# A change to a kernel

A Trainium2 kernel in raw Bass. Each change is traced through the code before it is run; then its result is given, and at the end why.

## The inputs

From the reference program:

~~~python
kernel_name = 'mk_conv_preact_d2_conv_nchw192_3fbcc0'
~~~

The reference program's inputs, by name, type and shape:

~~~text
x: float32 [64, 192, 56, 56]
L0_conv_z: float32 [1, 32, 55, 55]
L0_conv_W1: float32 [64, 32]
L0_conv_b1: float32 [64]
L0_conv_f1: float32 [1, 64, 1, 1]
L0_conv_W2: float32 [64, 64]
L0_conv_b2: float32 [64]
L0_conv_f2: float32 [1, 64, 1, 1]
L0_conv_W3: float32 [192, 64]
L0_conv_deltas: float32 [1, 192, 1, 1]
L0_conv_shift: float32 [1, 192, 1, 1]
L0_conv_bias: float32 [1, 192, 1, 1]
L0_conv_distance_map: float32 [1, 1, 55, 55]
L1_conv_gq: float32 [192]
L1_conv_gk: float32 [192]
L1_conv_gv: float32 [192]
L1_conv_Wq: float32 [128, 192]
L1_conv_Wk: float32 [128, 192]
L1_conv_Wv: float32 [128, 192]
L1_conv_mem_kv: float32 [2, 4, 4, 32]
L1_conv_Wo: float32 [192, 128]
L1_conv_bo: float32 [192]
L1_conv_Wr: float32 [192, 384]
~~~

## The kernel

This version passes the check below. Parts that the changes do not touch are left out, as marked.

~~~python
from contextlib import ExitStack
import numpy as np
import concourse.bass as bass
from concourse import mybir
ALU = mybir.AluOpType
ACT = mybir.ActivationFunctionType
F32 = mybir.dt.float32
AX = mybir.AxisListType
B, C, H, W = 64, 192, 56, 56
KH = 55
MID = KH // 2
GROUPS, CG = 32, C // 32
FEMB, FORD = 32, 64
L = H + MID
U = L // 2 + 1
NE = 2 * W - 1
HB = B // 2
HALF = 64
KP = HALF + H
EPS = 1e-5
WP = 64
HC = C // 2
A_UNITS = [3, 3, 3, 3, 2, 2]
# ... lines 24 to 29 stand in the diff
    th = 2 * np.pi / L * (np.outer(h, u) % L)
    fwd = np.zeros((KP, 2, 2, U), np.float64)
    inv = np.zeros((2, U, 2, KP), np.float64)
    mean = np.zeros((KP, KP), np.float64)
    weight = np.where(u == 0, 1.0, 2.0) / L
    for p in range(2):
        rows = slice(HALF * p, HALF * p + H)
# ... lines 37 to 40 left out
        mean[rows, rows] = 1.0 / (2 * H)
    tk = 2 * np.pi / L * (np.outer(i - MID, u) % L)
    taps = np.concatenate([np.cos(tk), -np.sin(tk)], axis=1)
    centre = (np.arange(KH) == MID).astype(np.float64)[:, None]
    f = lambda a: np.ascontiguousarray(a, dtype=np.float32)
    return {
# ... lines 47 to 59 stand in the diff
    TWO_PI_HI = 6.28125
# ... lines 61 to 77 stand in the diff
        absd = sb("absd", [KH, C])
        centre = sb("centre", [KH, 1])
# ... lines 80 to 142 stand in the diff
                        n = m * NB + g
                        if n >= 2:
                            pe.wait_ge(dft_re, n - 1)
                            pe.wait_ge(dft_im, n - 1)
                        for j in range(JB):
                            mm = pe.matmul(pf[0:HC, n % 2, 2 * U * j:2 * U * j + 2 * U],
                                           k[:, KH - 1 - (JB * g + j), HC * m:HC * m + HC], taps_dft[:],
                                           start=True, stop=True)
# ... lines 151 to 222 stand in the diff
                    m, g = divmod(n, NB)
# ... lines 224 to 238 stand in the diff
    with ExitStack() as ctx:
# ... lines 240 to 246 stand in the diff
        prod = sb("prod", [2 * W, HB, 2, U])
        prodT = sb("prodT", [2 * U, RING, 2, W])
# ... lines 249 to 256 stand in the diff
        scale = sb("scale", [KP, HB])
        shift = sb("shift", [KP, HB])
        rs = sb("rs", [KP, CI, 2, HB])
# ... lines 260 to 282 stand in the diff
                            .then_inc(x_in[slot], 16)
                def load_toep(par, channel):
                    for p, r, a in ((0, 0, 0), (0, 1, 1), (1, 0, 2), (1, 1, 0)):
                        src = khat[channel, a, 0:W * U]
                        src = bass.AP(tensor=src.tensor, offset=src.offset, ap=[[U, W], [1, W * U]])
                        sp.dma_start(toep[HALF * p:HALF * p + W, par, r, :, :].rearrange("w v u -> w (v u)"), src)\
                            .then_inc(toep_in[par], 16)
                def step(it, n, last):
# ... lines 291 to 294 left out
                    for p in range(2):
                        sp.dma_start(x1[HB * p:HB * p + HB, channel].rearrange("b h w -> h b w"),
                                     x[HALF * p:HALF * p + H, s, c, :, :]).then_inc(stored[n % 2], 16)
                        sp.dma_start(rsum[channel, :, p].rearrange("a h b -> h a b"), rs[HALF * p:HALF * p + H, n])\
                            .then_inc(stored[n % 2], 16)
                    if not last or n + 3 < CI:
                        sp.wait_ge(b_mm, it * NBU + (n + 2) * B_UNITS)
                        load_toep((n + 1) % 2, channel + 3)
# ... lines 303 to 314 stand in the diff
                    with sp.Fori(0, IT - 1) as it:
                        for n in range(CI):
                            step(it, n, False)
                for n in range(CI):
                    step(IT - 1, n, True)
                for s in range(2):
# ... lines 321 to 330 stand in the diff
                    over = lambda a: a[:].rearrange("p (b o) -> p b o", o=1).broadcast_to([KP, HB, W])
                    if c == 0:
                        pool.wait_ge(scaled, 2 * (it * 2 + n // CG + 1))
                    pool.wait_ge(a_mm, it * NA + (n + 1) * len(A_UNITS))
                    nc.gpsimd.tensor_tensor(xn[0:KP, c, :, 0:W], x[0:KP, s, c], over(scale), ALU.mult)\
                        .then_inc(multiplied, 1)
# ... lines 337 to 343 stand in the diff
                    with pool.Fori(0, IT - 1) as it:
                        for n in range(CI):
# ... lines 346 to 349 left out
            def _(pe):
# ... lines 351 to 379 left out
                def turn(it, n, k):
                    unit = n * T_UNITS + k
                    if k == 0:
                        pe.wait_ge(b_act, it * NBU + (n + 1) * B_UNITS + 2)
                    if unit % 2 == 0:
                        pe.wait_ge(t_act, it * (NT // 2) + unit // 2 + 1)
                    else:
                        pe.wait_ge(t_dve, it * (NT // 2) + unit // 2 + 1)
                    for r in range(T_MM):
                        mm = pe.transpose(pt[0:2 * U, unit % 2, 2 * W * r:2 * W * r + 2 * W],
                                          prod[:, T_MM * k + r].rearrange("p a u -> p (a u)"), eye[0:2 * W, 0:2 * W])
                    mm.then_inc(t_mm, 1)
                def inverse(it, n, k):
                    unit = n * D_UNITS + k
                    pe.wait_ge(d_dve, it * ND + unit + 1)
                    pe.wait_ge(t_act, it * (NT // 2) + (n * T_UNITS + 2 * k) // 2 + 2)
                    pe.wait_ge(t_dve, it * (NT // 2) + (n * T_UNITS + 2 * k) // 2 + 2)
                    for r in range(2):
                        mm = pe.matmul(pd[0:KP, unit % 2, 0:D_BQ * W], inv[:, r, :],
                                       prodT[:, D_BQ * k % RING:D_BQ * k % RING + D_BQ, r, :], start=(r == 0), stop=(r == 1))
                    mm.then_inc(d_mm, 1)
# ... lines 401 to 404 left out
                def channels(it, last):
                    for s in range(2):
                        more = not (last and s == 1)
                        for c in range(CG):
                            n = s * CG + c
                            if c == CG - 2 and more:
# ... lines 411 to 430 stand in the diff
                if IT > 1:
# ... lines 432 to 435 left out
            def _(act):
# ... lines 437 to 439 left out
                def forward_out(it, n, units=range(len(A_UNITS))):
                    for k in units:
                        size = A_UNITS[k]
                        unit = n * len(A_UNITS) + k
                        act.wait_ge(a_mm, it * NA + A_FREE + unit + 1)
                        copy_xhat(nc.scalar, 0, unit, k, size).then_inc(a_act, 1)
# ... lines 446 to 463 left out
                def turn_out(it, n, k):
                    unit = n * T_UNITS + k
                    act.wait_ge(t_mm, it * NT + unit + 1)
                    nc.scalar.activation(
                        prodT[:, T_MM * k % RING:T_MM * k % RING + T_MM].rearrange("p b r v -> p (b r v)"),
                        pt[0:2 * U, unit % 2, 0:T_MM * 2 * W], ACT.Copy).then_inc(t_act, 1)
# ... lines 470 to 475 left out
                def channels(it, last):
                    for s in range(2):
                        more = not (last and s == 1)
# ... lines 479 to 490 stand in the diff
                act.sem_inc(b_act, 2)
# ... lines 492 to 499 left out
            def _(dve):
                def bn(slot, images):
                    for b in images:
                        ins = nc.vector.bn_stats(stats[:, b, :], x[0:KP, slot, :, b, :])
                    ins.then_inc(st, 1)
# ... lines 505 to 548 left out
                def turn_out(it, n, k):
                    unit = n * T_UNITS + k
                    dve.wait_ge(t_mm, it * NT + unit + 1)
                    nc.vector.tensor_copy(
                        prodT[:, T_MM * k % RING:T_MM * k % RING + T_MM].rearrange("p b r v -> p (b r v)"),
                        pt[0:2 * U, unit % 2, 0:T_MM * 2 * W]).then_inc(t_dve, 1)
                def inverse_out(it, n, k):
                    s, c = divmod(n, CG)
                    unit = n * D_UNITS + k
                    dve.wait_ge(d_mm, it * ND + unit + 1)
                    rows = x[0:KP, s, c, D_BQ * k:D_BQ * k + D_BQ, :]
                    y = pd[0:KP, unit % 2, 0:D_BQ * W].rearrange("p (b w) -> p b w", w=W)[:, :, ::-1]
                    nc.vector.tensor_tensor(rows, y, rows, ALU.add)\
                        .then_inc(d_dve, 1)
# ... lines 563 to 566 left out
                def square_sums(it, n, k):
                    dve.wait_ge(squared, (it * CI + n) * 2 + k + 1)
                    nc.vector.reduce_sum(rs[:, n, 1, HB // 2 * k:HB // 2 * k + HB // 2], square[:], AX.X)\
                        .then_inc(sq_summed, 1)
                def channels(it, last):
                    for s in range(2):
                        done = it * 2 + s + 1
                        more = not (last and s == 1)
                        for c in range(CG):
                            n = s * CG + c
                            if c in STAT_CH and more:
                                if c == 1:
                                    dve.wait_ge(x_in[1 - s], 32 * CG * (it + 1 + s))
                                bn(1 - s, STAT_CH[c])
                                if c == CG - 3:
# ... lines 582 to 607 stand in the diff
                if IT > 1:
# ... lines 609 to 611 left out
def attention(nc, d, x1, rsum, y, images=B):
    HEADS, DH, NMEM, REP = 4, 32, 4, 160
    HID = HEADS * DH
    SCALE = DH ** -0.5
    PX = 2 * W
    BLOCKS = H * W // PX
    UNITS, UB = BLOCKS // 2, 2
    TERMS = H + W
    KEYS = 68
    MEM = HALF
    FOURS = images // 4
    LAPS = UNITS - 2
    with ExitStack() as ctx:
        sb = lambda n, s: ctx.enter_context(nc.sbuf_tensor("t_" + n, s, F32))
        ps = lambda n, k=1: ctx.enter_context(nc.psum_tensor("t_" + n, [128, k, 512], F32))
        sem = lambda n: ctx.enter_context(nc.semaphore("t_" + n))
# ... lines 628 to 634 left out
        ind = sb("ind", [PX, UB + W])
# ... lines 636 to 640 left out
        stat = sb("stat", [HC, 4, 2, B])
        cols = sb("cols", [HC, 4, 4, 2])
# ... lines 643 to 646 left out
        Q = sb("Q", [HID, 2, W])
        K = sb("K", [HID, 2, HEADS, KEYS])
        E = sb("E", [W, 2, HEADS, KEYS])
# ... lines 650 to 653 left out
        V = sb("V", [KEYS, 2, HID])
        O = Q
# ... lines 656 to 658 left out
        gains = sb("gains", [HC, 3, 2])
# ... lines 660 to 662 left out
        tot = first[:, 1024:1024 + 4 * B].rearrange("p (a m b) -> p a m b", a=2, m=2)
        gmean = first[:, 1280:1280 + HC]
        var = first[:, 1376:1376 + 2 * B].rearrange("p (m b) -> p m b", m=2)
        bo = first[:, 1504:1506]
        wc = sb("wc", [HID, 2, C])
        bias = sb("bias", [HC, 2, 2])
        eye = sb("eye", [128, 128])
# ... lines 670 to 681 stand in the diff
                eng.wait_ge(S[name], value)
# ... lines 683 to 696 left out
        with nc.Block() as block:
            @block.sync
            def _(sp):
# ... lines 700 to 717 stand in the diff
                    sp.dma_start(x[0:HC, k, m], x1[where(four, k), HC * m:HC * m + HC]).then_inc(x_in[k], 16)
                def store(four, k, m):
                    sp.dma_start(y[where(four, k), HC * m:HC * m + HC], x[0:HC, k, m]).then_inc(stored[k][m], 16)
                def leave(four, k):
                    sp.wait_ge(S["added0"], four * 4 + k + 1)
                    store(four, k, 0)
# ... lines 724 to 731 stand in the diff
                    with sp.Fori(0, FOURS - 1) as it:
                        for k in range(4):
                            leave(it, k)
                            for m in range(2):
                                sp.wait_ge(stored[k][m], it * 16 + 16)
# ... lines 737 to 743 left out
            def _(pool):
                pool.sem_inc(S["added"], 2)
                pool.memset(K[:], 0.0).then_inc(S["cleared"], 1)
                pool.memset(ones[:], 1.0).then_inc(S["cleared"], 1)
# ... lines 748 to 755 stand in the diff
                        wait(pool, "term_made", i + 2)
# ... lines 757 to 761 left out
                schedule(pool, step)
# ... lines 763 to 773 stand in the diff
                    for o in range(2):
                        for t in range(2):
                            for m in range(2):
# ... lines 777 to 782 stand in the diff
                    pe.wait_ge(S["k_in"], 16 * 24)
                    pe.wait_ge(S["v_in"], 16 * 2)
# ... lines 785 to 880 left out
                schedule(pe, step)
# ... lines 882 to 894 stand in the diff
                                         pturn[0:PX, u % 2, 0:UB * C], ACT.Copy)
                    if u > 1:
                        wait(act, "turned", n * UNITS + (UNITS + u - 1))
                    elif u == 0:
                        wait(act, "n_sqrt", n + 1)
                    for r in range(UB):
                        ins = nc.scalar.activation(junk[:, u % 2, r], pturn[0:PX, u % 2, C * r:C * r + C], ACT.Square,
                                                   accum_out=n2[:, UB * u + r:UB * u + r + 1])
                    ins.then_inc(S["turned"], 1)
# ... lines 904 to 945 left out
            @block.vector
# ... lines 947 to 966 stand in the diff
                        .then_inc(S["v1"], 1)
                    dve.wait_ge(S["v1"], 1)
                    nc.vector.tensor_tensor(both(stat[:, 3]), both(stat[:, 2]), both(stat[:, 2]), ALU.mult)\
                        .then_inc(S["v2"], 1)
                    dve.wait_ge(S["v2"], 1)
# ... lines 972 to 974 left out
                    nc.vector.tensor_scalar(var, var, 0.0, EPS, ALU.max, ALU.add).then_inc(S["v4"], 1)
# ... lines 976 to 978 left out
                    nc.vector.tensor_scalar(stat[:, 0], stat[:, 3], 1.0 / W, None, ALU.mult).then_inc(S["v6"], 1)
                    nc.vector.tensor_tensor(stat[:, 1], stat[:, 2], stat[:, 3], ALU.mult).then_inc(S["v6"], 1)
# ... lines 981 to 1095 left out
                schedule(dve, step)
def laid_out(a):
# ... lines 1098 to 1111 stand in the diff
    out["Wo"], out["bo"] = halves(t["Wo"]), halves(t["bo"])
    out["WrT"] = halves(t["Wr"].reshape(C, 2, C).transpose(2, 1, 0))
    out["gains"] = halves(np.stack([t["gq"], t["gk"], t["gv"]], axis=1)).transpose(0, 2, 1)
# ... lines 1115 to 1126 stand in the diff
    from concourse.bass_utils import run_bass_kernel_spmd
# ... lines 1128 to 1135 left out
~~~

## The check

Each version is built for the chip and then run in the instruction-level simulator with its race detector on. The run must end, and the outputs must be finite and agree with the reference within bounds. A version can fail by a data race, a semaphore race, a deadlock, NaN or inf, wrong values, a read of memory that it has not written, or a refusal by the build. The simulator fills memory that was never written with NaN and refuses most reads of bytes that still belong to an earlier tile. The race detector takes semaphore waits and drains, with what follows from them, as order. Queue order serves between TensorE's matmuls and transposes, except in the row-tile case below; on another engine it does not order a compute instruction's write after an earlier compute instruction's read, whatever the distance. It also counts as data races, when nothing orders them, two engines on one PSUM bank and 32-partition quadrant, reads included; two matmuls from different row tiles of one tiling mode into one bank and quadrant; and two Pool instructions in which different Q7 cores both read or both write the same 16 partitions, the cores being counted from each operand's start partition. A wait on an engine's compute instruction covers its earlier compute instructions. Most reads of SBUF or PSUM bytes last written under another tensor's name are refused, padding included.

## Change 1, to the kernel above

~~~diff
--- before.py
+++ after.py
@@ -24,6 +24,7 @@
 B_UNITS, B_MM = 6, 7
 T_UNITS, T_MM = 8, 4
 D_UNITS, D_BQ = 4, 8
+MIX = "A0 A1 A2 A3 T0 T1 A4 T2 T3 D0 A5 T4 T5 D1 T6 T7 D2 D3".split()
 assert B_UNITS * B_MM == U and T_UNITS * T_MM == HB and D_UNITS * D_BQ == HB and 2 * sum(A_UNITS) == HB
 def constants():
     h, u, i = np.arange(H), np.arange(U), np.arange(KH)
@@ -47,13 +48,14 @@
         "k_fwd": f(fwd.reshape(KP, 4 * U)), "k_inv": f(inv.reshape(2 * U, 2 * KP)), "k_mean": f(mean),
         "k_gmean": f(np.kron(np.eye(HC // CG), np.full((CG, CG), 1.0 / (CG * H * W)))),
         "k_taps": f(taps), "k_centre": f(centre),
+        "k_ones": f(np.ones((1, 8 * H * W))),
         "k_ind": f(np.hstack([np.kron(np.eye(2), np.ones((W, 1))), np.tile(np.eye(W), (2, 1))])), "k_eye": f(np.eye(128)), "k_eye_2w": f(np.eye(2 * W)),
     }
-def filters(nc, d, khat):
-    NPOS = KH * KH
-    NCH = 7
-    CH = NPOS // 7 + 1
-    chunks = [(a, min(a + CH, NPOS)) for a in range(0, NPOS, CH)]
+def filters(nc, d, khat, shared):
+    JH = MID + 1
+    NPOS = JH * KH
+    NCH, CJ = 4, JH // 4
+    CH = CJ * KH
     PI = float(np.pi)
     INV2PI = float(np.float32(1 / (2 * np.pi)))
     ROUND = float(1.5 * 2 ** 23)
@@ -61,17 +63,21 @@
     TWO_PI_LO = float(np.float32(2 * np.pi - 6.28125))
     PI_IN = 3.1415925
     JB = 5
+    NB = KH // JB
+    LO = W - 1 - MID
+    FIRST = 5
+    assert NCH * CJ == JH and 2 * FORD == 128 and NB * JB == KH
+    x, stats, x_in, spare_clear, st = (shared[n] for n in ("x", "stats", "x_in", "spare_clear", "st"))
     with ExitStack() as ctx:
         sb = lambda n, s: ctx.enter_context(nc.sbuf_tensor("f_" + n, s, F32))
         sem = lambda n: ctx.enter_context(nc.semaphore("f_" + n))
-        z = sb("z", [FEMB, NPOS])
-        arg = sb("arg", [FORD, NPOS])
-        turns = sb("turns", [FORD, NPOS])
-        h1 = sb("h1", [FORD, NPOS])
+        arg = sb("arg", [2 * FORD, NPOS])
+        turns = sb("turns", [2 * FORD, NPOS])
+        h1 = sb("h1", [2 * FORD, NPOS])
         w1T = sb("w1T", [FEMB, FORD])
-        w2T = sb("w2T", [FORD, FORD])
-        w3T = sb("w3T", [FORD, C])
-        vec = sb("vec", [FORD, 4])
+        w2T = sb("w2T", [2 * FORD, FORD])
+        w3T = sb("w3T", [2 * FORD, 2, C])
+        vec = sb("vec", [2 * FORD, 4])
         dist = sb("dist", [KH, KH])
         ndist = sb("ndist", [KH, KH])
         chan = sb("chan", [KH, 3, C])
@@ -80,63 +86,82 @@
         taps_dft = sb("taps", [KH, 2 * U])
         k = sb("k", [KH, KH, C])
         kf = sb("kf", [HC, 3, NE, U])
+        z = kf[0:FEMB].rearrange("p a e u -> p (a e u)")[:, 0:KH * KH]
         pnet = ctx.enter_context(nc.psum_tensor("f_pnet", [128, 2, 512], F32))
         pk = ctx.enter_context(nc.psum_tensor("f_pk", [128, 2, 512], F32))
         pf = ctx.enter_context(nc.psum_tensor("f_pf", [128, 2, 512], F32))
-        loaded, absed = sem("loaded"), sem("absed")
+        net_in, loaded, absed, w3_clear = sem("net_in"), sem("loaded"), sem("absed"), sem("w3_clear")
         net_mm, arg_made, red, sine = sem("net_mm"), sem("arg_made"), sem("red"), sem("sine")
         decayed, shifted, tap_mm, tap_made, biased = sem("decayed"), sem("shifted"), sem("tap_mm"), sem("tap_made"), sem("biased")
         dft_mm, dft_re, dft_im, zeroed, negated = sem("dft_mm"), sem("dft_re"), sem("dft_im"), sem("zeroed"), sem("negated")
-        stored = sem("stored")
-        NB = KH // JB
+        stored = [sem("stored0"), sem("stored1")]
+        NET_LOADS, LOADS = 5 * 16, 8 * 16
+        def pair(g):
+            return k[:, g:g + MID + 1:MID, :] if g < MID else k[:, KH - 1:KH, :]
         with nc.Block() as block:
             @block.sync
             def _(sp):
-                def whole(dst, src):
-                    sp.dma_start(dst, src).then_inc(loaded, 16)
-                whole(z[:], d["z"])
-                whole(w1T[:], d["W1T"])
-                whole(w2T[:], d["W2T"])
-                whole(w3T[:], d["W3T"])
-                for n, name in enumerate(("b1", "f1", "b2", "f2")):
-                    whole(vec[:, n:n + 1], d[name])
-                whole(dist[:], d["distance_map"])
-                for n, name in enumerate(("deltas", "shift", "bias")):
-                    v = d[name]
-                    whole(chan[:, n, :], bass.AP(tensor=v.tensor, offset=v.offset, ap=[[0, KH], [1, C]]))
-                whole(centre[:], d["k_centre"])
-                whole(taps_dft[:], d["k_taps"])
+                def whole(dst, src, s):
+                    sp.dma_start(dst, src).then_inc(s, 16)
+                whole(z, d["z"], net_in)
+                whole(w1T[:], d["W1T"], net_in)
+                for h in range(2):
+                    whole(vec[FORD * h:FORD * h + FORD, :], d["vec"], net_in)
+                whole(w2T[0:FORD, :], d["W2T"], net_in)
+                whole(w2T[FORD:2 * FORD, :], d["W2T"], loaded)
+                whole(dist[:], d["distance_map"], loaded)
+                v = d["chan"]
+                whole(chan[:], bass.AP(tensor=v.tensor, offset=v.offset, ap=[[0, KH], [C, 3], [1, C]]), loaded)
+                whole(centre[:], d["k_centre"], loaded)
+                whole(taps_dft[:], d["k_taps"], loaded)
+                sp.wait_ge(w3_clear, 1)
+                for h in range(2):
+                    whole(w3T[FORD * h:FORD * h + FORD, h, :], d["W3T"], loaded)
+                whole(shared["mean"][:], d["k_mean"], loaded)
+                for s in range(2):
+                    sp.wait_ge(spare_clear, s + 1)
+                    for c in range(CG):
+                        for p in range(2):
+                            sp.dma_start(x[HALF * p:HALF * p + H, s, c, :, :], d["x"][s * CG + c, p])\
+                                .then_inc(x_in[s], 16)
                 for m in range(2):
-                    sp.wait_ge(dft_re, NB * (m + 1))
-                    sp.wait_ge(dft_im, NB * (m + 1))
-                    sp.wait_ge(negated, NB * (m + 1))
-                    sp.wait_ge(zeroed, 2)
-                    sp.dma_start(khat[HC * m:HC * m + HC].rearrange("c a n -> c (a n)"),
-                                 kf[:].rearrange("c a e u -> c (a e u)")).then_inc(stored, 16)
-                sp.wait_ge(stored, 32)
-            LOADS = 14 * 16
+                    for piece, (rows, banks) in enumerate(((slice(0, LO + FIRST * JB), FIRST),
+                                                           (slice(LO + FIRST * JB, NE), NB))):
+                        sp.wait_ge(dft_re, NB * m + banks)
+                        sp.wait_ge(dft_im, NB * m + banks)
+                        sp.wait_ge(negated, NB * m + banks)
+                        sp.wait_ge(zeroed, 2)
+                        dst = khat[HC * m:HC * m + HC].rearrange("c a (e u) -> c a e u", u=U)[:, :, rows, :]
+                        sp.dma_start(dst.rearrange("c a e u -> c a (e u)"),
+                                     kf[:, :, rows, :].rearrange("c a e u -> c a (e u)")).then_inc(stored[piece], 16)
+                for piece in range(2):
+                    sp.wait_ge(stored[piece], 32)
             @block.tensor
             def _(pe):
-                pe.wait_ge(loaded, LOADS)
+                pe.wait_ge(net_in, NET_LOADS)
                 for layer in range(2):
-                    lhs, rhs = ((w1T, z), (w2T, h1))[layer]
                     if layer:
-                        pe.wait_ge(sine, NCH)
-                    for n, (a, b) in enumerate(chunks):
+                        pe.wait_ge(loaded, LOADS)
+                    for n in range(NCH):
                         g = layer * NCH + n
+                        if layer:
+                            pe.wait_ge(sine, n + 1)
                         if g >= 2:
                             pe.wait_ge(arg_made, g - 1)
-                        pe.matmul(pnet[0:FORD, g % 2, 0:b - a], lhs[:], rhs[:, a:b],
-                                  start=True, stop=True).then_inc(net_mm, 1)
+                        for h in range(2):
+                            part = slice(FORD * h, FORD * h + FORD)
+                            if layer:
+                                lhs, rhs = w2T[part, :], h1[part, CH * n:CH * n + CH]
+                            else:
+                                lhs, rhs = w1T[:], z[:, MID * KH * h + CH * n:MID * KH * h + CH * n + CH]
+                            mm = pe.matmul(pnet[part, g % 2, 0:CH], lhs, rhs, start=True, stop=True)
+                        mm.then_inc(net_mm, 1)
                 pe.wait_ge(sine, 2 * NCH)
-                cols = h1[:].rearrange("p (i j) -> p j i", j=KH)
-                for g in range((KH + 1) // 2):
+                for g in range(JH):
                     if g >= 2:
                         pe.wait_ge(tap_made, g - 1)
-                    for j in range(2 * g, min(2 * g + 2, KH)):
-                        mm = pe.matmul(pk[0:KH, g % 2, C * (j % 2):C * (j % 2) + C], cols[:, j, :], w3T[:],
-                                       start=True, stop=True)
-                    mm.then_inc(tap_mm, 1)
+                    pe.matmul(pk[0:KH, g % 2, 0:2 * C], h1[:, KH * g:KH * g + KH],
+                              w3T[:].rearrange("p h c -> p (h c)"), start=True, stop=True).then_inc(tap_mm, 1)
                 pe.wait_ge(biased, 1)
                 for m in range(2):
                     for g in range(NB):
@@ -151,72 +176,79 @@
                         mm.then_inc(dft_mm, 1)
             @block.scalar
             def _(act):
+                for g in range(2 * NCH):
+                    n = g % NCH
+                    act.wait_ge(red, 5 * g + 5)
+                    nc.scalar.activation(h1[:, CH * n:CH * n + CH], arg[:, CH * n:CH * n + CH], ACT.Sin)\
+                        .then_inc(sine, 1)
                 act.wait_ge(loaded, LOADS)
                 nc.scalar.activation(absd[:], chan[:, 0, :], ACT.Abs).then_inc(absed, 1)
                 act.wait_ge(absed, 2)
-                for j in range(KH):
-                    e = nc.scalar.activation(k[:, j, :], absd[:], ACT.Exp, scale=ndist[:, j:j + 1])
-                e.then_inc(decayed, 1)
-                for g in range(2 * NCH):
-                    a, b = chunks[g % NCH]
-                    act.wait_ge(red, 5 * g + 5)
-                    nc.scalar.activation(h1[:, a:b], arg[:, a:b], ACT.Sin).then_inc(sine, 1)
+                for g in range(JH):
+                    for j in ((g, MID + g) if g < MID else (KH - 1,)):
+                        e = nc.scalar.activation(k[:, j, :], absd[:], ACT.Exp, scale=ndist[:, j:j + 1])
+                    e.then_inc(decayed, 1)
                 for n in range(2 * NB):
                     m, g = divmod(n, NB)
                     act.wait_ge(dft_mm, n + 1)
                     if n == 0:
                         act.wait_ge(zeroed, 2)
-                    if n == NB:
-                        act.wait_ge(stored, 16)
+                    if n >= NB:
+                        act.wait_ge(stored[0 if g < FIRST else 1], 16)
                     src = pf[0:HC, n % 2, 0:2 * U * JB].rearrange("p (j r u) -> p r j u", j=JB, r=2)
-                    e0 = W - 1 - MID + JB * g
+                    e0 = LO + JB * g
                     nc.scalar.activation(kf[:, 0, e0:e0 + JB, :], src[:, 0], ACT.Copy).then_inc(dft_re, 1)
                     nc.scalar.activation(kf[:, 1, e0:e0 + JB, :], src[:, 1], ACT.Copy).then_inc(dft_im, 1)
             @block.gpsimd
             def _(pool):
-                lo = W - 1 - MID
-                for a in range(3):
-                    x = pool.memset(kf[:, a, 0:lo, :], 0.0)
-                x.then_inc(zeroed, 1)
-                for a in range(3):
-                    x = pool.memset(kf[:, a, lo + KH:NE, :], 0.0)
-                x.then_inc(zeroed, 1)
+                pool.memset(w3T[:], 0.0).then_inc(w3_clear, 1)
+                pool.wait_ge(w3_clear, 1)
+                for s in range(2):
+                    pool.memset(x[32:64, s], 0.0).then_inc(spare_clear, 1)
+                pool.wait_ge(loaded, LOADS)
+                pool.wait_ge(spare_clear, 2)
+                for g in range(JH):
+                    n = 2 if g < MID else 1
+                    pool.wait_ge(decayed, g + 1)
+                    nc.gpsimd.tensor_tensor(pair(g), pair(g), chan[:, 1:2, :].broadcast_to([KH, n, C]), ALU.add)\
+                        .then_inc(shifted, 1)
+                pool.wait_ge(shifted, JH)
+                for rows in (slice(0, LO), slice(LO + KH, NE)):
+                    for a in range(3):
+                        y = pool.memset(kf[:, a, rows, :], 0.0)
+                    y.then_inc(zeroed, 1)
             @block.vector
             def _(dve):
-                dve.wait_ge(loaded, LOADS)
-                nc.vector.tensor_scalar(ndist[:], dist[:], -1.0, None, ALU.mult).then_inc(absed, 1)
                 for g in range(2 * NCH):
                     layer, n = divmod(g, NCH)
-                    a, b = chunks[n]
-                    x, t = arg[:, a:b], turns[:, a:b]
+                    part = slice(CH * n, CH * n + CH)
+                    v, t = arg[:, part], turns[:, part]
                     bcol, fcol = vec[:, 2 * layer:2 * layer + 1], vec[:, 2 * layer + 1:2 * layer + 2]
                     dve.wait_ge(net_mm, g + 1)
                     if layer:
                         dve.wait_ge(sine, n + 1)
-                    nc.vector.tensor_scalar(x, pnet[0:FORD, g % 2, 0:b - a], bcol, fcol, ALU.add, ALU.mult)\
+                    nc.vector.tensor_scalar(v, pnet[:, g % 2, 0:CH], bcol, fcol, ALU.add, ALU.mult)\
                         .then_inc(arg_made, 1)
                     dve.wait_ge(arg_made, g + 1)
-                    nc.vector.tensor_scalar(t, x, INV2PI, ROUND, ALU.mult, ALU.add).then_inc(red, 1)
+                    nc.vector.tensor_scalar(t, v, INV2PI, ROUND, ALU.mult, ALU.add).then_inc(red, 1)
                     dve.wait_ge(red, 5 * g + 1)
                     nc.vector.tensor_scalar(t, t, ROUND, None, ALU.subtract).then_inc(red, 1)
                     dve.wait_ge(red, 5 * g + 2)
-                    nc.vector.scalar_tensor_tensor(x, t, -TWO_PI_HI, x, ALU.mult, ALU.add).then_inc(red, 1)
+                    nc.vector.scalar_tensor_tensor(v, t, -TWO_PI_HI, v, ALU.mult, ALU.add).then_inc(red, 1)
                     dve.wait_ge(red, 5 * g + 3)
-                    nc.vector.scalar_tensor_tensor(x, t, -TWO_PI_LO, x, ALU.mult, ALU.add).then_inc(red, 1)
+                    nc.vector.scalar_tensor_tensor(v, t, -TWO_PI_LO, v, ALU.mult, ALU.add).then_inc(red, 1)
                     dve.wait_ge(red, 5 * g + 4)
-                    nc.vector.tensor_scalar(x, x, PI_IN, -PI_IN, ALU.min, ALU.max).then_inc(red, 1)
-                dve.wait_ge(decayed, 1)
-                shift = chan[:, 1:2, :].broadcast_to([KH, KH, C])
-                nc.vector.tensor_tensor(k[:], k[:], shift, ALU.add).then_inc(shifted, 1)
-                dve.wait_ge(shifted, 1)
-                for g in range((KH + 1) // 2):
-                    js = slice(2 * g, min(2 * g + 2, KH))
-                    n = js.stop - js.start
+                    nc.vector.tensor_scalar(v, v, PI_IN, -PI_IN, ALU.min, ALU.max).then_inc(red, 1)
+                    if g == NCH - 1:
+                        dve.wait_ge(loaded, LOADS)
+                        nc.vector.tensor_scalar(ndist[:], dist[:], -1.0, None, ALU.mult).then_inc(absed, 1)
+                for g in range(JH):
+                    n = 2 if g < MID else 1
+                    dve.wait_ge(shifted, g + 1)
                     dve.wait_ge(tap_mm, g + 1)
-                    nc.vector.tensor_tensor(k[:, js, :], k[:, js, :],
-                                            pk[0:KH, g % 2, 0:C * n].rearrange("p (j c) -> p j c", j=n),
-                                            ALU.mult).then_inc(tap_made, 1)
-                dve.wait_ge(tap_made, (KH + 1) // 2)
+                    nc.vector.tensor_tensor(pair(g), pair(g), pk[0:KH, g % 2, C * (2 - n):2 * C]
+                                            .rearrange("p (j c) -> p j c", j=n), ALU.mult).then_inc(tap_made, 1)
+                dve.wait_ge(tap_made, JH)
                 nc.vector.scalar_tensor_tensor(k[:, MID, :], chan[:, 2, :], centre[:, 0:1], k[:, MID, :],
                                                ALU.mult, ALU.add).then_inc(biased, 1)
                 for n in range(2 * NB):
@@ -224,15 +256,19 @@
                     dve.wait_ge(dft_im, n + 1)
                     if n == 0:
                         dve.wait_ge(zeroed, 2)
-                    e0 = W - 1 - MID + JB * g
+                    e0 = LO + JB * g
                     nc.vector.tensor_scalar(kf[:, 2, e0:e0 + JB, :], kf[:, 1, e0:e0 + JB, :], -1.0, None,
                                             ALU.mult).then_inc(negated, 1)
-def convolution(nc, d, khat, x1, rsum, groups=GROUPS):
+                    if n == 0:
+                        dve.wait_ge(x_in[0], 32 * CG)
+                    for b in range(HB * n // (2 * NB), HB * (n + 1) // (2 * NB)):
+                        ins = nc.vector.bn_stats(stats[:, b, :], x[0:KP, 0, :, b, :])
+                ins.then_inc(st, 3)
+def convolution(nc, d, khat, x1, rsum, shared, groups=GROUPS):
     IT = groups // 2
     CI = 2 * CG
     NA, NBU, NT, ND = len(A_UNITS) * CI, B_UNITS * CI, T_UNITS * CI, D_UNITS * CI
     RING = 4 * T_MM
-    FIRST, REST = range(len(A_UNITS) - 1), range(len(A_UNITS) - 1, len(A_UNITS))
     AHEAD = 2
     A_FREE = len(A_UNITS) * CG
     STAT_CH = {1: range(0, 11), 2: range(11, 22), 3: range(22, 32)}
@@ -240,7 +276,7 @@
         sb = lambda n, s: ctx.enter_context(nc.sbuf_tensor("c_" + n, s, F32))
         ps = lambda n: ctx.enter_context(nc.psum_tensor("c_" + n, [128, 2, 512], F32))
         sem = lambda n: ctx.enter_context(nc.semaphore("c_" + n))
-        x = sb("x", [128, 2, CG, HB, W])
+        x, stats, mean, x_in, st = (shared[n] for n in ("x", "stats", "mean", "x_in", "st"))
         xn = sb("xn", [128, CG, HB, WP])
         xhat = sb("xhat", [128, 2 * U, HB])
         toep = sb("toep", [128, 2, 2, W, U])
@@ -249,8 +285,6 @@
         fwd = sb("fwd", [KP, 4 * U])
         inv = sb("inv", [2 * U, 2, KP])
         eye = sb("eye", [2 * W, 2 * W])
-        mean = sb("mean", [KP, KP])
-        stats = sb("stats", [KP, HB, 6])
         part = sb("part", [KP, 3, HB])
         q = sb("q", [KP, 2, HB])
         mv = sb("mv", [KP, 3, HB])
@@ -260,23 +294,22 @@
         square = sb("square", [KP, HB // 2, W])
         pa, pb, pt, pd = ps("pa"), ps("pb"), ps("pt"), ps("pd")
         const_in, cleared = sem("const_in"), sem("cleared")
-        x_in = [sem("x_in0"), sem("x_in1")]
         toep_in = [sem("toep_in0"), sem("toep_in1")]
         a_mm, a_act, a_dve = sem("a_mm"), sem("a_act"), sem("a_dve")
         b_mm, b_act = sem("b_mm"), sem("b_act")
         t_mm, t_act, t_dve = sem("t_mm"), sem("t_act"), sem("t_dve")
         d_mm, d_dve = sem("d_mm"), sem("d_dve")
-        st, q_made, mean_mm, mv_read, var_made, std_made, sc = (
-            sem("st"), sem("q_made"), sem("mean_mm"), sem("mv_read"), sem("var_made"), sem("std_made"), sem("sc"))
+        q_made, mean_mm, mv_read, var_made, std_made, sc = (
+            sem("q_made"), sem("mean_mm"), sem("mv_read"), sem("var_made"), sem("std_made"), sem("sc"))
         scaled, multiplied, normed, summed, squared, sq_summed = sem("scaled"), sem("multiplied"), sem("normed"), sem("summed"), sem("squared"), sem("sq_summed")
         stored = [sem("stored0"), sem("stored1")]
         with nc.Block() as block:
             @block.sync
             def _(sp):
                 for dst, name in ((fwd[:], "k_fwd"), (inv[:].rearrange("p r h -> p (r h)"), "k_inv"),
-                                  (eye[:], "k_eye_2w"), (mean[:], "k_mean")):
+                                  (eye[:], "k_eye_2w")):
                     sp.dma_start(dst, d[name]).then_inc(const_in, 16)
-                sp.wait_ge(cleared, 3)
+                sp.wait_ge(cleared, 1)
                 def load_x(slot, c, channel):
                     for p in range(2):
                         sp.dma_start(x[HALF * p:HALF * p + H, slot, c, :, :], d["x"][channel, p])\
@@ -303,12 +336,8 @@
                     if not last:
                         sp.wait_ge(stored[n % 2], 64 * (it * (CI // 2) + n // 2 + 1))
                         load_x(s, c, channel + CI)
-                for s in range(2):
-                    for c in range(CG):
-                        load_x(s, c, s * CG + c)
-                    if s == 0:
-                        load_toep(0, 0)
-                        load_toep(1, 1)
+                load_toep(0, 0)
+                load_toep(1, 1)
                 sp.wait_ge(b_mm, B_UNITS)
                 load_toep(0, 2)
                 if IT > 1:
@@ -321,10 +350,6 @@
                     sp.wait_ge(stored[s], 64 * IT * (CI // 2))
             @block.gpsimd
             def _(pool):
-                pool.memset(x[32:64, 0], 0.0).then_inc(cleared, 1)
-                pool.memset(x[32:64, 1], 0.0).then_inc(cleared, 1)
-                pool.memset(toep[32:64], 0.0).then_inc(cleared, 1)
-                pool.wait_ge(cleared, 3)
                 pool.memset(xn[:, :, :, W:WP], 0.0).then_inc(cleared, 1)
                 def normalise(it, n):
                     s, c = divmod(n % CI, CG)
@@ -337,7 +362,7 @@
                     pool.wait_ge(multiplied, it * CI + n + 1)
                     nc.gpsimd.tensor_tensor(xn[0:KP, c, :, 0:W], xn[0:KP, c, :, 0:W], over(shift), ALU.add)\
                         .then_inc(normed, 1)
-                pool.wait_ge(cleared, 4)
+                pool.wait_ge(cleared, 2)
                 for n in range(AHEAD):
                     normalise(0, n)
                 if IT > 1:
@@ -411,20 +436,18 @@
                                 pe.wait_ge(d_dve, it * ND + n * D_UNITS + 2)
                                 group_mean(it * 2 + s + 2)
                             toeplitz(it, n)
-                            if n < CI - 1 or more:
-                                forward(it, n + 1, FIRST)
-                            for k in range(T_UNITS):
-                                turn(it, n, k)
-                                if k == 1 and (n < CI - 1 or more):
-                                    forward(it, n + 1, REST)
-                                if k == 1 and c == CG - 2 and more:
-                                    pe.wait_ge(mv_read, it * 2 + s + 2)
-                                if k >= 3 and k % 2 == 1:
-                                    inverse(it, n, k // 2 - 1)
-                            inverse(it, n, D_UNITS - 1)
+                            for kind, k in MIX:
+                                if kind == "A" and (n < CI - 1 or more):
+                                    forward(it, n + 1, (int(k),))
+                                if kind == "T":
+                                    turn(it, n, int(k))
+                                if kind == "D":
+                                    if k == "0" and c == CG - 2 and more:
+                                        pe.wait_ge(mv_read, it * 2 + s + 2)
+                                    inverse(it, n, int(k))
                 pe.sem_inc(a_mm, A_FREE)
-                pe.wait_ge(const_in, 64)
-                pe.wait_ge(cleared, 4)
+                pe.wait_ge(const_in, 48)
+                pe.wait_ge(cleared, 2)
                 group_mean(1)
                 pe.wait_ge(mv_read, 1)
                 forward(0, 0)
@@ -479,12 +502,11 @@
                         for c in range(CG):
                             n = s * CG + c
                             product_out(it, n, it * 2 + s + 2 if c == CG - 2 and more else None)
-                            if n < CI - 1 or more:
-                                forward_out(it, n + 1, FIRST)
-                            for k in range(0, T_UNITS, 2):
-                                turn_out(it, n, k)
-                                if k == 0 and (n < CI - 1 or more):
-                                    forward_out(it, n + 1, REST)
+                            for kind, k in MIX:
+                                if kind == "A" and (n < CI - 1 or more):
+                                    forward_out(it, n + 1, (int(k),))
+                                if kind == "T" and int(k) % 2 == 0:
+                                    turn_out(it, n, int(k))
                             for k in range(2):
                                 squares(it, n, k)
                 act.sem_inc(a_act, 2)
@@ -582,26 +604,22 @@
                                     q_of(done + 1, False)
                             if c == CG - 2 and more:
                                 scales(done + 1, False)
-                            if n < CI - 1 or more:
-                                forward_out(it, n + 1, FIRST)
-                            for k in range(1, T_UNITS, 2):
-                                turn_out(it, n, k)
-                                if k == 1 and (n < CI - 1 or more):
-                                    forward_out(it, n + 1, REST)
-                                if k >= 3:
-                                    inverse_out(it, n, k // 2 - 1)
-                            square_sums(it, n, 0)
-                            inverse_out(it, n, D_UNITS - 1)
+                            for kind, k in MIX:
+                                if kind == "A" and (n < CI - 1 or more):
+                                    forward_out(it, n + 1, (int(k),))
+                                if kind == "T" and int(k) % 2 == 1:
+                                    turn_out(it, n, int(k))
+                                if kind == "D":
+                                    if int(k) == D_UNITS - 1:
+                                        square_sums(it, n, 0)
+                                    inverse_out(it, n, int(k))
                             sums(it, n)
                             square_sums(it, n, 1)
                 dve.sem_inc(a_dve, 2)
                 dve.sem_inc(sq_summed, 1)
                 dve.sem_inc(t_dve, 1)
                 dve.sem_inc(d_dve, 2)
-                dve.wait_ge(cleared, 4)
-                dve.wait_ge(x_in[0], 32 * CG)
-                for images in STAT_CH.values():
-                    bn(0, images)
+                nc.vector.memset(toep[32:64], 0.0).then_inc(cleared, 1)
                 q_of(1, True)
                 scales(1, True)
                 forward_out(0, 0)
@@ -670,12 +688,13 @@
         ones = sb("ones", [128, 128])
         pturn, psum, pshift = ps("pturn", 2), ps("psum"), ps("pshift")
         pq, psc, pt = ps("pq"), ps("psc", 2), ps("pt")
-        names = """w_in k_in v_in sum_in cleared scaled gm_mm tots gm_copy v1 v2 v3 v4 v5 v6 wc_mm wc_made
+        names = """w_in k_in v_in cleared scaled gm_mm tots gm_copy v1 v2 v3 v4 v5 v6 wc_mm wc_made
             fetched diag_made shift_mm shift_in turn_mm turned n_sqrt n_max n_inv weighted sums_mm v_ready cs_made
             f_made fsq_made fn_mm fn_sqrt fn_max fn_inv qk_mm qk_made s_mm mx_made s_sub e_made z_k z_m z_made z_inv
             e_norm t_mm et_made v_mm v_made o_mm o_made term_mm term_made row_added added row_added0 added0 rows_in""".split()
         S = {n: sem(n) for n in names}
         x_in = [sem(f"x_in{k}") for k in range(4)]
+        sum_in = [[sem(f"sum_in{a}_{m}") for m in range(2)] for a in range(2)]
         stored = [[sem(f"stored{k}_{m}") for m in range(2)] for k in range(4)]
         def wait(eng, name, value):
             if not (isinstance(value, int) and value <= 0):
@@ -700,18 +719,12 @@
                 for dst, src, s in (
                         (wq[:], d["WqT"], "w_in"), (wk[:], d["WkT"], "w_in"), (wv[:], d["WvT"], "w_in"),
                         (wo, d["Wo"], "w_in"), (wr, d["WrT"], "w_in"), (bo, d["bo"], "w_in"),
-                        (gains[:], d["gains"], "w_in"), (eye[:], d["k_eye"], "w_in"), (ind[:], d["k_ind"], "w_in"), (gmean, d["k_gmean"], "w_in")):
+                        (gains[:], d["gains"], "w_in"), (eye[:], d["k_eye"], "w_in"), (ind[:], d["k_ind"], "w_in"), (gmean, d["k_gmean"], "w_in"),
+                        (x[HC:HC + 1].rearrange("p k m h w -> p (k m h w)"), d["k_ones"], "w_in")):
                     sp.dma_start(dst, src).then_inc(S[s], 16)
                 for m in range(2):
                     for dst, a in ((sums, 0), (squares, 1)):
-                        sp.dma_start(dst[:, m], rsum[HC * m:HC * m + HC, a]).then_inc(S["sum_in"], 16)
-                sp.wait_ge(S["cleared"], 6)
-                for t in range(2):
-                    for j in range(3):
-                        for h in range(HEADS):
-                            sp.dma_start(K[DH * h:DH * h + DH, t, h, W + NMEM * j:W + NMEM * j + NMEM],
-                                         d["mem_kT"][h]).then_inc(S["k_in"], 16)
-                    sp.dma_start(V[MEM:MEM + NMEM, t, :], d["mem_v"]).then_inc(S["v_in"], 16)
+                        sp.dma_start(dst[:, m], rsum[HC * m:HC * m + HC, a]).then_inc(sum_in[a][m], 16)
                 def where(four, k):
                     return HB * (k // 2) + four * 2 + k % 2
                 def load(four, k, m):
@@ -724,8 +737,16 @@
                     sp.wait_ge(S["added"], four * 4 + k + 3)
                     store(four, k, 1)
                 for k in range(4):
+                    if k == 0:
+                        sp.wait_ge(S["cleared"], 5)
+                        for t in range(2):
+                            for j in range(3):
+                                for h in range(HEADS):
+                                    sp.dma_start(K[DH * h:DH * h + DH, t, h, W + NMEM * j:W + NMEM * j + NMEM],
+                                                 d["mem_kT"][h]).then_inc(S["k_in"], 16)
+                            sp.dma_start(V[MEM:MEM + NMEM, t, :], d["mem_v"]).then_inc(S["v_in"], 16)
                     if k == 2:
-                        sp.wait_ge(S["tots"], 2)
+                        sp.wait_ge(S["tots"], 1)
                     for m in range(2):
                         load(0, k, m)
                 if FOURS > 1:
@@ -748,8 +769,6 @@
                 pool.memset(bias[:], 0.0).then_inc(S["cleared"], 1)
                 pool.memset(V[:], 0.0).then_inc(S["cleared"], 1)
                 pool.memset(weights[:], 0.0).then_inc(S["cleared"], 1)
-                pool.wait_ge(S["cleared"], 5)
-                pool.memset(x[HC:HC + 1], 1.0).then_inc(S["cleared"], 1)
                 def step(it, j, prep, turn, weigh, attend):
                     if attend:
                         i, slot = it * 4 + (j - 1), (j - 1) % 4
@@ -763,11 +782,8 @@
             @block.tensor
             def _(pe):
                 def before():
-                    pe.wait_ge(S["w_in"], 10 * 16)
-                    pe.wait_ge(S["cleared"], 6)
-                    pe.wait_ge(S["tots"], 2)
-                    pe.matmul(pq[0:HC, 0, 0:4 * B], gmean, tot.rearrange("p a m b -> p (a m b)"),
-                              start=True, stop=True).then_inc(S["gm_mm"], 1)
+                    pe.wait_ge(S["w_in"], 11 * 16)
+                    pe.wait_ge(S["cleared"], 5)
                     for t in range(2):
                         for m in range(2):
                             pe.matmul(psc[0:HID, t, 0:C], wo[:, m, :], wr[:, m, t, :], start=(m == 0), stop=(m == 1))
@@ -777,6 +793,9 @@
                                 mm = pe.matmul(pt[0:HC, 0, o:o + 1], wr[:, m, t, HC * o:HC * o + HC], bo[:, m:m + 1],
                                                start=(t + m == 0), stop=(t + m == 2))
                     mm.then_inc(S["wc_mm"], 1)
+                    pe.wait_ge(S["tots"], 1)
+                    pe.matmul(pq[0:HC, 0, 0:4 * B], gmean, tot.rearrange("p a m b -> p (a m b)"),
+                              start=True, stop=True).then_inc(S["gm_mm"], 1)
                     pe.wait_ge(S["scaled"], 3)
                     pe.wait_ge(S["wc_made"], 3)
                     pe.wait_ge(S["gm_copy"], 1)
@@ -882,13 +901,13 @@
             @block.scalar
             def _(act):
                 def before():
-                    act.wait_ge(S["v4"], 1)
-                    nc.scalar.activation(stat[:, 1], var, ACT.Sqrt).then_inc(S["v5"], 1)
                     act.wait_ge(S["wc_mm"], 1)
                     for t in range(2):
                         nc.scalar.activation(wc[:, t, :], psc[0:HID, t, 0:C], ACT.Copy).then_inc(S["wc_made"], 1)
                     act.wait_ge(S["cleared"], 3)
                     nc.scalar.activation(bias[:, 0, :], pt[0:HC, 0, 0:2], ACT.Copy).then_inc(S["wc_made"], 1)
+                    act.wait_ge(S["v4"], 1)
+                    nc.scalar.activation(stat[:, 1], var, ACT.Sqrt).then_inc(S["v5"], 1)
                 def turn_out(n, j, u):
                     wait(act, "turn_mm", n * UNITS + (UNITS + u + 1))
                     nc.scalar.activation(xT[:, (j + 1) % 2, UB * u:UB * u + UB, :].rearrange("p b c -> p (b c)"),
@@ -947,20 +966,20 @@
             def _(dve):
                 dve.sem_inc(S["term_made"], 1)
                 def before():
-                    dve.wait_ge(S["w_in"], 10 * 16)
+                    dve.wait_ge(S["w_in"], 11 * 16)
                     root = float(C) ** 0.5
                     for j, w in enumerate((wq, wk, wv)):
                         for m in range(2):
                             ins = nc.vector.tensor_scalar(w[:, m, :], w[:, m, :], gains[:, j, m:m + 1], root,
                                                           ALU.mult, ALU.mult)
                         ins.then_inc(S["scaled"], 1)
-                    dve.wait_ge(S["sum_in"], 64)
-                    for a in range(2):
-                        for m in range(2):
+                    for m in range(2):
+                        for a in range(2):
+                            dve.wait_ge(sum_in[a][m], 16)
                             ins = nc.vector.reduce_sum(
                                 tot[:, a, m, :].rearrange("p (g q) -> p g q", g=2),
                                 (sums, squares)[a][:, m].rearrange("p g h q -> p g q h"), AX.X)
-                        ins.then_inc(S["tots"], 1)
+                    ins.then_inc(S["tots"], 1)
                     both = lambda a: a.rearrange("p m b -> p (m b)")
                     dve.wait_ge(S["gm_mm"], 1)
                     nc.vector.tensor_scalar(both(stat[:, 2]), pq[0:HC, 0, 0:2 * B], -1.0, None, ALU.mult)\
@@ -1098,14 +1117,12 @@
     t = {n.split("conv_")[-1]: np.asarray(v) for n, v in a.items()}
     out = {
         "x": t["x"].reshape(2, HB, C, H, W).transpose(2, 0, 3, 1, 4),
-        "z": t["z"].reshape(FEMB, KH * KH),
+        "z": t["z"].reshape(FEMB, KH, KH).transpose(0, 2, 1).reshape(FEMB, KH * KH),
         "W1T": t["W1"].T, "W2T": t["W2"].T, "W3T": t["W3"].T,
         "distance_map": t["distance_map"].reshape(KH, KH),
     }
-    for n in ("b1", "f1", "b2", "f2"):
-        out[n] = t[n].reshape(FORD, 1)
-    for n in ("deltas", "shift", "bias"):
-        out[n] = t[n].reshape(1, C)
+    out["vec"] = np.stack([t[n].reshape(FORD) for n in ("b1", "f1", "b2", "f2")], axis=1)
+    out["chan"] = np.stack([t[n].reshape(C) for n in ("deltas", "shift", "bias")])
     halves = lambda a: np.moveaxis(a.reshape((2, HC) + a.shape[1:]), 0, 1)
     for n in ("Wq", "Wk", "Wv"):
         out[n + "T"] = halves(t[n].T)
@@ -1115,12 +1132,23 @@
     out["mem_kT"] = t["mem_kv"][0].transpose(0, 2, 1)
     out["mem_v"] = t["mem_kv"][1].transpose(1, 0, 2).reshape(t["mem_kv"].shape[2], -1)
     return out
+def shared_places(nc, ctx):
+    sb = lambda n, s: ctx.enter_context(nc.sbuf_tensor("s_" + n, s, F32))
+    sem = lambda n: ctx.enter_context(nc.semaphore("s_" + n))
+    return {
+        "x": sb("x", [128, 2, CG, HB, W]),
+        "stats": sb("stats", [KP, HB, 6]),
+        "mean": sb("mean", [KP, KP]),
+        "x_in": [sem("x_in0"), sem("x_in1")], "spare_clear": sem("spare_clear"), "st": sem("st"),
+    }
 def program(nc, d, y):
     khat = nc.dram_tensor("khat", (C, 3, NE * U), F32, kind="Internal").ap()
     x1 = nc.dram_tensor("x1", (B, C, H, W), F32, kind="Internal").ap()
     rsum = nc.dram_tensor("rsum", (C, 2, 2, H, HB), F32, kind="Internal").ap()
-    filters(nc, d, khat)
-    convolution(nc, d, khat, x1, rsum)
+    with ExitStack() as ctx:
+        shared = shared_places(nc, ctx)
+        filters(nc, d, khat, shared)
+        convolution(nc, d, khat, x1, rsum, shared)
     attention(nc, d, x1, rsum, y)
 def kernel(**inputs):
     import concourse.bacc as bacc
~~~

### Trace

1. The hunks in order.
 - MIX: an order string of A0–A5, T0–T7, D0–D3 for the convolution.
 - constants: adds k_ones, (1, 8·56·56).
 - filters: positions folded into two halves on 128 partitions. JH = 28, NPOS = 1540, NCH = 4, CJ = 7, CH = 385. z becomes a view of kf. w3T becomes block diagonal. New semaphores net_in, w3_clear, stored[2]. Shared x, stats, mean, x_in, spare_clear, st.
 - filters sync, tensor, scalar, gpsimd, vector: loads reordered, x loaded early, Exp after Sin, shift on Pool, bn_stats inside the DFT loop, khat stored in two pieces.
 - convolution: shared tensors, const_in 48, cleared 2, toep spare rows cleared on DVE, MIX interleave.
 - attention: ones row by DMA, sum_in split, tots 1, matmul order, cleared 5.
 - laid_out: z transposed, vec, chan. shared_places and program.

2. Folding. z is (j,i)-ordered, column j·55+i. Half h starts at 27·55·h = 1485h and takes 1540, ending at 3025 = 55². Chunk n is 385 wide, within a 512 bank. Half 0 holds j = 0..27, half 1 holds j = 27..54. At tap g, h1[:, 55g:55g+55] gives 128 x 55, and w3T is [128, 2·192 = 384]; output row i, first 192 columns j = g, next 192 j = 27+g. pair(g) = k[:, g:g+28:27], which is g and g+27, for g < 27; for g = 27, k[:, 54:55] reads columns C·(2−1):2C, half 1 at j = 54. Every j from 0 to 54 is covered once: 0..26, 27..53, 54. Exp covers the same set. This closes.

3. Layer matmuls. Layer 0: lhs w1T at partitions 0–31, output partitions 0–63 or 64–127, so row tile 0 in different column tiles and quadrants. Layer 1: h=0 takes rows 0–63 with output 0–63; h=1 takes rows 64–127 with output 64–127. These are different row tiles of one bank, but quadrants 0–1 against 2–3. The stated check flags one bank and quadrant only, so it does not fire. Next, tap matmuls use all 128 rows into pk, a different tensor and bank. Row tiles of different modes touch pnet and pk separately. Layer 1 to layer 0 on pnet: layer 1's g=4 writes bank 0 after arg_made ≥ 3, which is DVE having read g=2; K=32 against K=64 writes are separated by that wait.

4. Is h1 overwritten safely? Layer 1 Sin for n writes h1 after red 5(g)+5, which follows net_mm g+1, so the layer 1 matmul has read it. arg in layer 1 waits sine n+1, so Sin of layer 0 has read arg. turns has the same-engine chain: t of chunk n in layer 1 comes after red waits; the last reader of t in layer 0 was red 5g'+4, waited at that chunk. arg written after the final clamp: sine covers. PE waits sine n+1 for layer 1 chunk n.
 - pnet reading: DVE reads bank g%2 whilst PE writes the other bank. PE at g waits arg_made g−1, which covers read g−2.

5. Loads. net_in: z, w1T, vec×2, w2T first half: 5·16. loaded: w2T second, dist, chan, centre, taps = 5; w3T×2 and mean = 8·16. The w3T DMAs wait w3_clear, Pool's first instruction. DVE reads vec only after net_mm, which follows net_in through PE. Layer 1 PE waits loaded. ndist at g = 3: DVE waits loaded 128; loaded depends on Pool only. absed reaches 2 from ACT Abs and DVE ndist; ACT's Abs comes after all Sins, needing DVE layer 1, which follows ndist. No cycle: PE layer 1 waits loaded, not absed. Two incrementers of absed with a wait for their total is met only by both. Activation Exp reads ndist [55,1] scale; written.

6. Does the DMA of w2T[64:128] or w3T[64h.., h, :] write the correct places? w3T [128, 2, 192], zeros elsewhere by memset. DMA after w3_clear 1. Right. shared["mean"] is [KP, KP] with KP = 120.

7. Pool: memset w3T; wait; memset x[32:64, s] for s 0, 1, increments spare_clear 1, 2. sync waits spare_clear s+1 then loads rows 0–55 and 64–119 of x. Rows 32–55 are overwritten after the memset. Rows 56–63 are zero. Two memsets touch the same 32:64 partitions at different bytes, so no cores differ. The w3T memset covers 0–127, each core its own 16; x[32:64] starts at partition 32. "Cores counted from each operand's start partition": core 0 writes partitions 32–47 in x, while in w3T core 2 wrote 32–47. That would be the race the check describes, both writing the same 16 partitions, but wait w3_clear 1 separates it. Next the tensor_tensors from partition 0 follow wait spare_clear 2. Then the kf memsets from 0 follow with the same start.

8. z aliases kf[0:32], first 3025 columns. U = 83//2+1 = 42. kf row holds 3·111·42 = 13986. Pool memsets kf after shifted JH, which follows decayed, hence all Sins, hence all layer 0 matmuls. ACT writes kf after zeroed 2. Same tensor name, so no stale-name fault. chan on Pool: loaded waited.

9. Pool add and k. ACT wrote pair(g), decayed g+1; Pool adds in place; DVE multiplies after shifted g+1 and tap_mm. Does k[:, MID] get correct bias? biased after tap_made 28. MID = 27 is in pair(0). PE waits biased, which covers every earlier DVE instruction. Operand check: pair(g) is [55, 2, 192], step 27·192; chan[:,1:2,:] broadcast_to [55, n, 192] legal on the same form as before. Pool increments zeroed twice: rows lo of 0..28 then 83..111; LO = 55−27 = 28.

10. DFT stage. JB = 5, NB = 11. Piece 0 rows 0..28+25 = 53, after 5 banks; piece 1 rows 53..111 after 11. For m=1, ACT g<5 waits stored[0] 16, else stored[1] 16. The sync queue for m=0 issues piece 0 after 5 banks, piece 1 after 11; m=1 ACT n=11 writes rows 28..33, in piece 0, and waits. n=16 writes from 53, waits stored[1]. DVE writes kf[2] after dft_im n+1, which follows ACT's wait. Is stored[0]≥16 ambiguous with a second DMA? The second DMA on stored[0] is issued after dft_re 16, which needs stored[0]≥16 first. Closed. Race of DVE reading kf[1] against DMA: read-read.
 - sync order: x loads wait spare_clear 1, 2, early. Fine.

11. DMA form: kf[:, :, rows, :] rearranged to c a (e u), contiguous inside; dst khat likewise. Both 96 x 3 x 2226, three dims. Good.

12. bn_stats: at n = 0, DVE waits x_in[0] 32·CG, CG = 6: 192 = 12 DMAs of 16. Images 32n/22..32(n+1)/22: n=0 gives 0..1, n=21 gives 30..32; the union is 0..31. n=21's ins exists. then_inc(st, 3) replaces three incs, so later st thresholds stay. Does bn_stats read rows 56–63? Zeroed by Pool; spare_clear reached sync before its x DMA, so x_in implies spare_clear. Is incrementing a compute semaphore by 3 legal? Earlier sem_inc uses 2; the Trainium skill says compute semaphores step "by 1" as the rule.13. Step 12's doubt is left open: no printed line refuses an increment of 3, and the rule gives no stated failure. Space in filters: kf 55944, k 42240, arg, turns and h1 18480, the rest 5916, together 122580; with shared 87264 (86016 + 768 + 480) that is 209844 bytes. The Trainium skill gives about 208 KiB usable, so it fits with about 3,000 to spare. Convolution only moves tensors into shared.

14. Convolution start. cleared now has two producers: Pool `pool.memset(xn[:, :, :, W:WP], 0.0).then_inc(cleared, 1)` and DVE `nc.vector.memset(toep[32:64], 0.0).then_inc(cleared, 1)`. PE and Pool wait for 2, the sum, which needs both. SP has `sp.wait_ge(cleared, 1)` and then `load_toep(0, 0)`, whose DMAs write toep rows 0–55 and 64–119, so partitions 32–55 overlap the memset. Which increment meets 1? Neither producer waits for the other: Pool's memset is its first instruction, DVE's follows only sem_incs. Pool's covers 6·32·8 = 1536 elements per partition, DVE's 2·2·56·42 = 9408, so Pool's may well arrive first while DVE still writes zeros. The old code waited for 3 on one engine's three memsets, with xn's increment behind a wait for 3. Nothing else on SP's printed path orders it after DVE's memset. This one stands: the wait can be met by the wrong increment, and the DMA then races the clear.

15. MIX. T order 0..7, D0 after T3, D1 after T5, D2 and D3 after T7; A0..A5 in order, the same string on PE, ACT and DVE. inverse k needs turns 2k and 2k+1: D0 needs T0, T1. T4 reuses ring slots 0–3, RING = 16 images against 4 per turn: T4 writes images 16–19, slot 0–3, read by D0 (images 0–7), issued before T4. T6 reuses slots 8–11, read by D1 (images 8–15), before T6. The ring's guard in turn_out shows no d_mm wait, but PE's turn k≥4 follows D0 on the in-order PE, and t_mm passes that on.

16. Attention. k_ones is 25088 = 4·2·56·56 elements for row 96. Loads of w_in are 11, matched by both waits of 11·16. cleared ends at 5 (K, ones, bias, V, weights), all Pool. tots 1 sits on the last reduce. gm_mm now follows wc_mm, and ACT's reordered before() waits wc_mm before v4, so no cycle arises.

17. Ranking. The filters and attention rewrites close in the printed lines. The fault is SP's `cleared` ≥ 1 with two unordered incrementing engines, present on every schedule as an ambiguous wait and likely met at the wait itself, ahead of the toep overlap that follows as a data race. The forecast is a semaphore race.

Verdict before the run: it fails with a semaphore race (chance of passing: 6 in 100).

### Result

The version failed with a semaphore race.

~~~text
SemaphoreRace: SP (I-866) waits for semaphore $125 c_cleared >= 1, which can be met by Pool (I-1755) (incremented it to 1) and also by DVE (I-7215) (incremented it to 2): on hardware the wait may pass after either.
~~~

## Trying a fix

Step 14 found this fault: the message's SP wait I-866 on `c_cleared` is `sp.wait_ge(cleared, 1)`, Pool's I-1755 is the `xn` memset and DVE's I-7215 the `toep` memset. The repair waits for the total, 2, as PE and Pool already do.

~~~diff
--- before.py
+++ after.py
@@ -310,5 +310,5 @@
                                   (eye[:], "k_eye_2w")):
                     sp.dma_start(dst, d[name]).then_inc(const_in, 16)
-                sp.wait_ge(cleared, 1)
+                sp.wait_ge(cleared, 2)
                 def load_x(slot, c, channel):
                     for p in range(2):
~~~

Each producer adds 1, so 2 is reached only when both memsets are done, and the `toep` DMAs then follow the clear of partitions 32 to 63. Neither memset waits for SP in the printed lines, so no cycle arises, and no space or other count changes. The remaining risk is a second fault that the first one hid, in the `MIX` order or in attention; the printed lines show none, so a pass is likely. Chance of passing: 86 in 100.

The patched version passed the check.

The pass confirms the forecast: the race is gone, and no hidden fault shows in `MIX` or attention. The patch cures the fault but orders a little more than needed: SP's `toep` loads now also wait for Pool's `xn` memset, giving up that possible overlap. A semaphore for the `toep` clear alone would avoid this. No other printed wait needs mending for this check. The patched version was not run on a chip.

## Why change 1 failed

For a wait for at least a count, an increment it did not count is safe if ordered after the wait or after the increments it counted. The message applies that rule. Before the change, SP's wait for 3 counted one engine's three memsets, and the `xn` increment stood behind `pool.wait_ge(cleared, 3)`.

A chip would be exposed too (not run): loading partitions 32–55 during DVE's clear can lose filter data.

The trace in hindsight. The forecast was right, and step 14 decided it. Its 1536 and 9408 elements recount correctly, as does step 13's space sum of 209844 bytes.

Step 11 is false: "both 96 x 3 x 2226". The first piece has 53 rows, so 53·42 = 2226, but the second has 58 rows, so 58·42 = 2436.

The doubt over `then_inc(st, 3)`, raised in step 12 and left open in step 13, is settled for this check: the patched version keeps that increment and passes. The `toep` overlap named in steps 14 and 17 is a consequence of the same fault, and the patched version does not have it.

To carry over. When an increment of a shared semaphore moves to another engine, check every wait below the full total: where each increment adds 1, each increment that the wait does not count must be ordered after the wait or after the increments that it counts, and the counted ones must include, for every write the wait protects, its own or, for a compute instruction's write, that of a later compute instruction on its engine, or that of an instruction whose engine had already passed a wait or an explicit drain that covers the write.
